# A change to a kernel

A Trainium2 kernel in raw Bass. Each change is traced through the code before it is run; then its result is given, and at the end why.

## The inputs

From the reference program:

~~~python
kernel_name = 'mk_adaln_attn_ffn_d1_seqx_r8_ce6c6a'
~~~

The reference program's inputs, by name, type and shape:

~~~text
x: float32 [32, 32, 512]
itok_B_0_15: int32 [32]
itok_B_78_3631: int32 [32]
L0_cond_weights: float32 [16, 32, 32]
L0_attn_Wq: float32 [512, 4096]
L0_attn_bq: float32 [4096]
L0_attn_Wk: float32 [512, 4096]
L0_attn_bk: float32 [4096]
L0_attn_Wv: float32 [512, 4096]
L0_attn_bv: float32 [4096]
L0_attn_Wo: float32 [4096, 512]
L0_attn_bo: float32 [512]
L0_attn_gq: float32 [4096]
L0_attn_gk: float32 [4096]
L0_cond2_log_dt: float32 [32]
L0_cond2_C: float32 [32, 64, 2]
L0_cond2_log_A_real: float32 [32, 64]
L0_cond2_A_imag: float32 [32, 64]
L0_cond2_D: float32 [32]
L0_ffn_gate: float32 [8, 16]
L0_ffn_kernel: float32 [512, 512]
L0_ffn_bias: float32 [512]
L0_ffn_lora_A: float32 [16, 32, 512]
L0_ffn_lora_B: float32 [16, 512, 32]
L0_ffn_lora_A_shared: float32 [32, 512]
L0_ffn_lora_B_shared: float32 [512, 32]
~~~

## The kernel

This version passes the check below. Parts that the changes do not touch are left out, as marked.

~~~python
import itertools
from contextlib import ExitStack
import concourse.bass as bass
from concourse import mybir
F32 = mybir.dt.float32
F32R = mybir.dt.float32r
I32 = mybir.dt.int32
ALU = mybir.AluOpType
ACT = mybir.ActivationFunctionType
AX_X = mybir.AxisListType.X
P = 128
BATCH, SEQ, FEAT = 32, 32, 512
TOK = BATCH * SEQ
HEADS, HD = 32, 128
INNER = HEADS * HD
KC = FEAT // P
G = TOK // P
MIX_ORDER = (0, 4, 1, 5, 2, 6, 3, 7)
BPG = P // SEQ
HALF = TOK // 2
QUAD = 4
NQ = HEADS // QUAD
NCOND, NLORA, RANK = 16, 16, 32
NSTATE = 64
CL, CA = 32, FEAT // 32
PADL = P + FEAT
# ... lines 27 to 38 left out
def build_program(nc, x, cond_idx, lengths, cond_w, wq, bq, wk, bk, wv, bv, wo, bo, gq, gk,
# ... lines 40 to 42 left out
    with ctx:
        def sb(name, shape, dt=F32, scope=ctx):
            return scope.enter_context(nc.sbuf_tensor(name, shape, dt))
        def sem(name):
            return ctx.enter_context(nc.semaphore(name))
# ... lines 48 to 61 left out
        gqk = sb("gqk", [P, HEADS])
        dqk = sb("dqk", [P, HEADS])
        inv_norm = sb("inv_norm", [P, G, 32])
        var_k = sb("var_k", [P, G, 32])
        var_q = sb("var_q", [P, G])
        row_max = sb("row_max", [P, QUAD * G])
        row_sum = sb("row_sum", [P, QUAD * G])
        row_inv = sb("row_inv", [P, QUAD * G])
# ... lines 70 to 75 stand in the diff
            return params[:, PARAM[name], :]
        def gap(kib):
            return (f"gap{next(gaps)}", [P, int(kib * KIB)], F32)
        gaps = itertools.count()
        (toep1,), (mix_hi, mix_lo) = overlay(
            [("toep1", [P, 16, 512], F32)],
            [("mix_hi", [P, KC, TOK], F32R), ("mix_lo", [P, KC, TOK], F32R)])
# ... lines 83 to 93 left out
        (mix_f,), (acc,) = overlay(
            [("mix_f", [P, KC, TOK], F32)],
            [("acc", [P, G, FEAT], F32)])
        (las_nat, las_t, lbs_nat, lbs_t, kzero), (sm_s, turns, prod), (y_tok, o_stage) = overlay(
            [("las_nat", [P, KC, 32], F32), ("las_t", [P, KC, RANK], F32),
             ("lbs_nat", [P, KC, RANK], F32), ("lbs_t", [P, KC, 32], F32), ("kzero", [32, P], F32)],
            [("sm_s", [P, QUAD, G, 32], F32), ("turns", [P, 16, 32], F32), ("prod", [P, 16, 32], F32)],
            [("y_tok", [P, 2, FEAT], F32), ("o_stage", [P, 2, FEAT], F32)])
# ... lines 102 to 107 stand in the diff
         (ffn_raw,),
         (t_hi, t_lo, w_raw0, w_hi0, w_lo0, w_raw1, w_hi1, w_lo1, qk_sb, sq, sumsq, bo_rows),
         (ffn_lo, ffn_hi, a_all, b_all, ax, fb_rows, mask, _, x2p, y_t, y_hi, y_lo),
# ... lines 111 to 116 stand in the diff
            [gap(16), ("a_turn", [P, G, KC, RANK], F32), ("b_turn", [P, G, KC, 32], F32)],
            [("ffn_raw", [P, KC, FEAT], F32)],
            [("t_hi", [P, KC, TOK], F32R), ("t_lo", [P, KC, TOK], F32R)] +
            [(f"w_{kind}{slot}", [P, n, 2 * HD], dt) for slot in range(2)
             for kind, n, dt in (("raw", 8, F32), ("hi", 7, F32R), ("lo", 7, F32R))] +
            [("qk_sb", [P, 2, 2, TOK], F32), ("sq", [P, 2, TOK], F32), ("sumsq", [P, 2, TOK], F32),
             ("bo_rows", [P, FEAT], F32)],
            [("ffn_lo", [P, KC, FEAT], F32R), ("ffn_hi", [P, KC, FEAT], F32R), ("a_all", [P, KC, G, 2 * RANK], F32),
# ... lines 125 to 134 left out
        def sm(name, lo=0, hi=P):
            return small[lo:hi, SM[name], :]
        x_in = [sem(f"x_in{n}") for n in range(4)]
        cond_in, prm_in, c_in, misc_in = sem("cond_in"), sem("prm_in"), sem("c_in"), sem("misc_in")
        c_dup = sem("c_dup")
        const_ok, sel_const = sem("const_ok"), sem("sel_const")
        condf_ok, hot_ok, mixt_ok = sem("condf_ok"), sem("hot_ok"), sem("mixt_ok")
        zero_ok = sem("zero_ok")
# ... lines 143 to 149 stand in the diff
        p1_mm, p2_mm, p3_mm, p4_mm, p5_mm, p6_mm, p7_mm = (sem(f"p{n}_mm") for n in range(1, 8))
        p1_ok, c11_ok, u2_ok, u3_ok, u4_ok, c12_ok, c22_ok, c21_ok = (
            sem(n) for n in ("p1_ok", "c11_ok", "u2_ok", "u3_ok", "u4_ok", "c12_ok", "c22_ok", "c21_ok"))
        q_sq, k_sq, q_ok, q_sum, k_sum = (sem(n) for n in ("q_sq", "k_sq", "q_ok", "q_sum", "k_sum"))
# ... lines 154 to 160 stand in the diff
        wvhi_ok, wvlo_ok, wohi_ok, wolo_ok = sem("wvhi_ok"), sem("wvlo_ok"), sem("wohi_ok"), sem("wolo_ok")
        v_mm, v_ok, pv_mm, ahi_ok, alo_ok = (sem(n) for n in ("v_mm", "v_ok", "pv_mm", "ahi_ok", "alo_ok"))
        wo_mm, acc_ok = sem("wo_mm"), sem("acc_ok")
        blocks_zero, soft, e_ok, p_ok = sem("blocks_zero"), sem("soft"), sem("e_ok"), sem("p_ok")
        toep_in0, toep_in1, ffn_in, bias_in = (sem(n) for n in ("toep_in0", "toep_in1", "ffn_in", "bias_in"))
        la_in, lb_in, gate_in, las_in, lbs_in = (sem(n) for n in ("la_in", "lb_in", "gate_in", "las_in", "lbs_in"))
        lora_tr, lora, turned, shared_out, lora_out = (sem(n) for n in ("lora_tr", "lora", "turned", "shared_out", "lora_out"))
        a_in, b_in, fhi_ok, flo_ok, yhi_ok, ylo_ok = (sem(n) for n in ("a_in", "b_in", "fhi_ok", "flo_ok", "yhi_ok", "ylo_ok"))
        mask_ok, x2p_ok, xt_mm = sem("mask_ok"), sem("x2p_ok"), sem("xt_mm")
        conv_mm, y_ok, ax_zero, ax_mm, ax_ok = (sem(n) for n in ("conv_mm", "y_ok", "ax_zero", "ax_mm", "ax_ok"))
        bias_ok = sem("bias_ok")
        turn_mm, yt_ok = sem("turn_mm"), sem("yt_ok")
        out_mm, out_ok = sem("out_mm"), sem("out_ok")
        out_dma = [sem("out_dma0"), sem("out_dma1")]
# ... lines 175 to 177 left out
        wv_cols = wv.rearrange("(c p) n -> p c n", p=P)
        wo_rows = wo.rearrange("(h d) n -> d h n", d=HD)
        def every_partition(ap, n, parts=P):
            return bass.AP(ap.tensor, 0, [[0, parts], [1, n]])
        def repeat(ap, axis, n):
            dims = [list(d) for d in ap.ap]
            dims.insert(axis, [0, n])
            return bass.AP(ap.tensor, ap.offset, dims)
# ... lines 186 to 194 left out
        def _(sp):
# ... lines 196 to 214 left out
            sp.wait_ge(tlo_ok, 4)
            sp.dma_start(acc[:], x_rows).then_inc(acc_in, 16)
            sp.wait_ge(lora_tr, 2)
            for c in range(KC):
                sp.dma_start(a_scr[:, c, :, 0:RANK], repeat(las_t[:, c, :], 1, G)).then_inc(shared_out, 16)
            for q in range(4):
                sp.dma_start(bs_scr.rearrange("r (c q o) -> q r c o", q=4, o=32)[q], lbs_t[quadrant(q)]).then_inc(shared_out, 16)
            sp.wait_ge(kzero_ok, 1)
            sp.dma_start(kpad[:, FEAT:], kzero[:, :]).then_inc(kpad_out, 16)
            with sp.Fori(3, HEADS // 2) as i:
# ... lines 225 to 232 stand in the diff
                sp.wait_ge(v_mm, t * G + G)
                load_v(t + 1)
                sp.wait_ge(wo_mm, t * G)
                load_o(t, wo_raw)
# ... lines 237 to 245 stand in the diff
            sp.wait_ge(tab_ok, 1)
            for c in range(KC):
                sp.dma_start(la_nat[quadrant(c)], lora_a[:, :, P * c:P * c + P].rearrange("n r f -> r n f")).then_inc(la_in, 16)
            load_pair(4)
            sp.wait_ge(kern_mm, 1)
            for c in range(KC):
# ... lines 252 to 255 left out
            sp.dma_start(kpad[:, 0:FEAT].rearrange("h (a c) -> a h c", a=CA), k_sb[:]).then_inc(kpad_out, 16)
            sp.wait_ge(v_mm, G * NQ)
            load_o(NQ - 1, wv_raw)
            sp.wait_ge(kpad_out, 32)
            sp.dma_start(toep1[:], bass.AP(kpad.tensor, 16 * PADL, [[1, P], [PADL, 16], [1, 512]])).then_inc(toep_in1, 16)
# ... lines 261 to 274 stand in the diff
            for k in range(2):
                lo = 2 * RANK * k
                sp.dma_start(b_all[lo:lo + RANK], bass.AP(bs_scr.tensor, 0, [[FEAT, RANK], [0, G // 2], [1, FEAT]])).then_inc(b_in, 16)
                sp.dma_start(b_all[lo + RANK:lo + 2 * RANK], b_scr.rearrange("r (j k) o -> k r j o", k=2)[k]).then_inc(b_in, 16)
            sp.wait_ge(wo_mm, G * NQ)
            sp.dma_start(fb_rows[:], every_partition(ffn_b, FEAT)).then_inc(bias_in, 16)
            for g in range(G):
                sp.wait_ge(out_ok, g + 1)
                sp.dma_start(out_rows[g], o_stage[:, g % 2, :]).then_inc(out_dma[g % 2], 16)
            for n in range(2):
                sp.wait_ge(out_dma[n], 16 * G // 2)
# ... lines 286 to 291 stand in the diff
            pool.wait_ge(sel_const, 1)
            gp.memset(ident[:], 0.0).then_inc(const_ok, 1)
            pool.wait_ge(const_ok, 1)
            gp.affine_select(out=ident[:], in_=ident[:], compare_op=ALU.not_equal, fill=1.0, base=0,
                             pattern=[[-1, P]], channel_multiplier=1).then_inc(const_ok, 1)
            def combine(h, slot, count, early=False):
                def part(name):
                    return w_raw[slot][:, W[name] + 1, :]
                if early:
                    done, base = ws_start, h * 4
                else:
                    done, base = ws_ok, h * 4 - 8
                    pool.wait_ge(wlo_ok, h - 1)
                pool.wait_ge(w_in[slot], count)
                gp.tensor_tensor(part("s1"), part("k1"), part("k2"), ALU.add).then_inc(done, 1)
                gp.tensor_tensor(part("s3"), part("q1"), part("k1"), ALU.subtract).then_inc(done, 1)
                pool.wait_ge(done, base + 2)
                gp.tensor_tensor(part("s2"), part("s1"), part("q1"), ALU.subtract).then_inc(done, 1)
                pool.wait_ge(done, base + 3)
                gp.tensor_tensor(part("s4"), part("q2"), part("s2"), ALU.subtract).then_inc(done, 1)
            def token_sums(n):
                b11, b12, b21, b22 = (mix_f[:, chunks, HALF * i + P * n:HALF * i + P * n + P]
                                      for chunks in (slice(0, 2), slice(2, 4)) for i in range(2))
                pool.wait_ge(mixf_ok, n + 1)
                pool.wait_ge(mixhi_ok, 2 * n + 2)
                gp.tensor_tensor(b11, b12, b11, ALU.subtract).then_inc(t_ok, 1)
                pool.wait_ge(t_ok, 4 * n + 1)
                gp.tensor_tensor(b12, b22, b12, ALU.subtract).then_inc(t_ok, 1)
                pool.wait_ge(t_ok, 4 * n + 2)
                gp.tensor_tensor(b22, b22, b11, ALU.subtract).then_inc(t_ok, 1)
                pool.wait_ge(t_ok, 4 * n + 3)
                gp.tensor_tensor(b21, b21, b22, ALU.subtract).then_inc(t_ok, 1)
            combine(0, 0, 32, early=True)
            pool.wait_ge(c_in, 16)
            for part in range(2):
                src = prm_nat[:, 9, :].rearrange("h (n two) -> h n two", two=2)[:, :, part]
                gp.tensor_copy(prm_nat[:, 7 + part, :].rearrange("h (d n) -> h d n", d=2),
                               repeat(src, 1, 2)).then_inc(c_dup, 1)
            gp.memset(ones[:], 1.0).then_inc(const_ok, 1)
            combine(1, 1, 32, early=True)
            for n in range(3):
                token_sums(n)
# ... lines 334 to 336 left out
                ins.then_inc(ssm, 1)
                pool.wait_ge(ssm, count[0])
            pool.wait_ge(prm_ok, 1)
# ... lines 340 to 350 stand in the diff
                step(gp.tensor_scalar(k, k, -MAGIC, None, ALU.add))
# ... lines 352 to 357 stand in the diff
                    step(gp.tensor_scalar(poly, poly, coeff, None, ALU.add))
                step(gp.tensor_scalar(k, k, 127.0, None, ALU.add))
                step(gp.tensor_scalar(k.bitcast(I32), k, 8388608.0, None, ALU.mult))
                step(gp.tensor_tensor(x, poly, k, ALU.mult))
            combine(2, 0, 64)
            step(gp.tensor_copy(sm("dt"), sm("log_dt")))
            exp_in_place(sm("dt"), sm("t0"), sm("t1"))
            combine(3, 1, 64)
            step(gp.tensor_copy(sm("ea"), param("log_a")))
            exp_in_place(sm("ea"), sm("t0"), sm("t1"))
            combine(4, 0, 96)
            step(gp.tensor_tensor(sm("t0"), sm("ea"), sm("dt"), ALU.mult))
            step(gp.tensor_scalar(sm("xr"), sm("t0"), -1.0, None, ALU.mult))
            step(gp.tensor_tensor(sm("th"), param("a_im"), sm("dt"), ALU.mult))
# ... lines 372 to 391 stand in the diff
            pool.wait_ge(c21_ok, HEADS)
            gp.memset(p_blocks[:], 0.0).then_inc(blocks_zero, 1)
            pool.wait_ge(p_ok, 1)
# ... lines 395 to 404 left out
            step(gp.tensor_tensor(expo[:], repeat(mult[:, 0:48], 2, 32), repeat(sm("xr"), 1, 48), ALU.mult))
# ... lines 406 to 422 left out
            step(gp.tensor_scalar(sm("t0"), sm("ex"), 1.0, None, ALU.add))
            step(gp.tensor_tensor(sm("t0"), sm("t0"), sm("thx"), ALU.mult))
            step(gp.tensor_tensor(sm("er"), sm("t0"), cos_th, ALU.mult))
            step(gp.tensor_tensor(sm("t1"), sin_half, sin_half, ALU.mult))
            step(gp.tensor_scalar(sm("t1"), sm("t1"), -2.0, None, ALU.mult))
            step(gp.tensor_tensor(sm("er"), sm("er"), sm("t1"), ALU.add))
            step(gp.tensor_tensor(sm("ei"), sm("ex"), sin_th, ALU.mult))
            step(gp.tensor_tensor(sm("t0"), sm("ei"), param("a_im"), ALU.mult))
            step(gp.tensor_tensor(sm("t1"), sm("er"), sm("ea"), ALU.mult))
            step(gp.tensor_tensor(sm("nr"), sm("t0"), sm("t1"), ALU.subtract))
            step(gp.tensor_tensor(sm("t0"), sm("er"), param("a_im"), ALU.mult))
            step(gp.tensor_tensor(sm("t1"), sm("ei"), sm("ea"), ALU.mult))
# ... lines 435 to 439 left out
            step(gp.tensor_tensor(sm("t0"), param("c_re"), sm("nr"), ALU.mult))
            step(gp.tensor_tensor(sm("t1"), param("c_im"), sm("ni"), ALU.mult))
            step(gp.tensor_tensor(sm("cr2"), sm("t0"), sm("t1"), ALU.subtract))
            step(gp.tensor_tensor(sm("t0"), param("c_re"), sm("ni"), ALU.mult))
            step(gp.tensor_tensor(sm("t1"), param("c_im"), sm("nr"), ALU.mult))
# ... lines 445 to 497 left out
        def _(pe):
            mm = nc.tensor.matmul
            def product3(out, terms, close=True):
                last = None
                for n, (lh, ll, rh, rl) in enumerate(terms):
                    mm(out, lh, rh, start=(n == 0), stop=False)
                    mm(out, lh, rl, start=False, stop=False)
                    last = mm(out, ll, rh, start=False, stop=(close and n == len(terms) - 1))
# ... lines 506 to 508 left out
            for n in range(2):
                last = mm(bank(n), onehot[:].rearrange("n q b -> n (q b)"), cond_nat[:, 512 * n:512 * n + 512],
# ... lines 511 to 513 left out
            for n, g in enumerate(MIX_ORDER):
# ... lines 515 to 519 left out
                for c in range(KC):
                    last = mm(bank(2 + n % 6)[:, P * c:P * c + P], x_nat[:, g, P * c:P * c + P],
# ... lines 522 to 527 left out
            for n in range(9):
                last = nc.tensor.transpose(bank(1)[:, 32 * n:32 * n + 32], prm_nat[:, n, :], ident[0:32, 0:32])
# ... lines 530 to 532 left out
            def product(n, block, slot, hi, lo, chunks, tok):
                last = None
                for i, c in enumerate(chunks):
# ... lines 536 to 539 left out
                    last = mm(bank(n), wl, hi[:, c, tok], start=False, stop=(i == 1))
# ... lines 541 to 555 left out
            def head_scores(h, slot):
# ... lines 557 to 560 left out
                for g in range(G):
                    last = mm(bank(6, 1024)[:, P * g:P * g + P], qk_sb[:, slot, 0, P * g:P * g + P],
# ... lines 563 to 607 left out
            def attend(t, first=False):
                pe.wait_ge(p_ok, t + 1)
                pe.wait_ge(v_ok, t * G + G)
                for u in range(8):
# ... lines 612 to 614 left out
                    for g in range(4 * half, 4 * half + 4):
                        last = mm(bank(2 + u % 4)[:, P * (g % 4):P * (g % 4) + P],
                                  v_sb[:, g, HD * h:HD * h + HD], p_blocks[:, h, g, :], start=True, stop=True)
                    last.then_inc(pv_mm, 1)
            def project_group(t, g, free=True, hi=wo_hi, lo=wo_lo):
                if free:
                    pe.wait_ge(acc_ok, t * 8 + (g - 1))
                tok = slice(P * g, P * g + P)
# ... lines 623 to 637 left out
            for n in range(2):
                last = mm(bank(2 + n), ones[:, :], sumsq[:, 1, HALF * n:HALF * n + HALF], start=True, stop=True)
            last.then_inc(vk_mm, 1)
            pe.wait_ge(q_sum, HEADS - 1)
            for g in range(G):
                last = mm(bank(5)[:, g:g + 1], sumsq[:, 0, P * g:P * g + P], ones[:, 0:1], start=True, stop=True)
# ... lines 644 to 654 left out
            def quad(t):
                attend(t)
                pe.wait_ge(wvlo_ok, t + 2)
                for g in range(G):
                    value_group(t + 1, g)
                project(t)
# ... lines 661 to 664 left out
            for h in range(SEQ):
                last = mm(bank(0, 1024)[0:CA, CL * h:CL * h + CL], u_tab[:, :, h], expo[:, 0:CL, h],
# ... lines 667 to 677 left out
            def transpose_x2(g):
# ... lines 679 to 681 left out
                for c in range(KC):
                    last = nc.tensor.transpose(bank(2 + g % 4)[:, P * c:P * c + P], acc[:, g, P * c:P * c + P],
# ... lines 684 to 694 left out
            def convolve(u):
# ... lines 696 to 702 left out
                for c in range(KC):
                    for q in range(BPG):
                        ch = 4 * u + q
                        last = mm(bank(2 + u % 2)[quadrant(q), P * c:FEAT], x2p[:, ch, c, :],
# ... lines 707 to 709 left out
            def turn(u):
# ... lines 711 to 714 left out
                for c in range(KC):
                    last = nc.tensor.transpose(bank(4 + u % 2)[:, P * c:P * c + P], y_tok[:, u % 2, P * c:P * c + P],
# ... lines 717 to 724 left out
            def down(j):
                if j >= 2:
                    pe.wait_ge(ax_ok, 2 * (j - 1))
                for c in range(KC):
                    last = mm(bank(4 + j % 2, 256), a_all[:, c, 2 * j:2 * j + 2, :].rearrange("p g r -> p (g r)"),
# ... lines 730 to 751 left out
        def _(act):
            sc = nc.scalar
# ... lines 754 to 775 left out
            def mix_out(n):
                tok = slice(P * MIX_ORDER[n], P * MIX_ORDER[n] + P)
# ... lines 778 to 781 left out
                sc.activation(mix_hi[:, :, tok], src, ACT.Copy).then_inc(mixhi_ok, 1)
# ... lines 783 to 789 left out
            sc.activation(params[:].rearrange("p n h -> p (n h)"), bank(1, 288), ACT.Copy).then_inc(prm_ok, 1)
            def bias(name, h):
                return params[:, PARAM[name], bass.ds(here(h), 1)]
            def halves(n):
# ... lines 794 to 800 stand in the diff
                dst = scores[:].rearrange("p h g k -> p (h g k)")[:, bass.ds(here(h) * (G * 32), G * 32)]
                for b in range(BPG):
                    src = bank(6, 1024)[quadrant(b), :].rearrange("p (g k) -> p g k", g=G)[:, :, quadrant(b)]
                    last = sc.activation(dst[quadrant(b), :].rearrange("p (g k) -> p g k", g=G), src, ACT.Copy)
                last.then_inc(s_ok, 1)
            def square_k(h, slot):
                act.wait_ge(c21_ok, h + 1)
                if isinstance(h, int) and h == 0:
                    out = sumsq[:, 1, :]
                else:
                    out = sq[:, 1, :]
                    if not (isinstance(h, int) and h == 1):
                        act.wait_ge(k_sum, h - 1)
                sc.activation(out, qk_sb[:, slot, 1, :], ACT.Square).then_inc(k_sq, 1)
# ... lines 815 to 826 left out
            def head(h, slot, last_head=False):
                first = isinstance(h, int) and h == 0
                if not (isinstance(h, int) and h < 2):
                    extract(h - 2)
                act.wait_ge(p1_mm, h + 1)
                sc.activation(qk_sb[:, slot, 1, halves(0)], bank(0), ACT.Identity, bias=bias("bk", h)).then_inc(p1_ok, 1)
                if first:
                    for n in range(4):
                        t_hi_out(n)
                else:
                    square_k(h - 1, 1 - slot)
                if last_head:
                    split_v0()
                else:
                    split_next(h, slot)
                act.wait_ge(c11_ok, h + 1)
                act.wait_ge(c12_ok, h + 1)
                if first:
                    sc.activation(sumsq[:, 0, :], qk_sb[:, slot, 0, :], ACT.Square).then_inc(q_sq, 1)
                else:
                    if not (isinstance(h, int) and h < 2):
# ... lines 848 to 857 stand in the diff
                for j in range(2):
# ... lines 859 to 866 stand in the diff
            def exp_scores(t):
                act.wait_ge(soft, t * 6 + 3)
                sc.activation(sm_s[:], sm_s[:], ACT.Exp).then_inc(e_ok, 1)
            def attn_out(t, units=range(8)):
                for u in units:
                    h, half = u % QUAD, u // QUAD
                    act.wait_ge(pv_mm, t * 8 + (u + 1))
                    at = here(t * QUAD + h)
                    sc.activation(attn_hi[:, h, HALF * half:HALF * half + HALF], bank(2 + u % 4), ACT.Identity,
                                  bias=params[:, PARAM["bv"], bass.ds(at, 1)]).then_inc(ahi_ok, 1)
            def split_o(t, hi=wo_hi, raw=wo_raw):
                act.wait_ge(wo_in, t * 16 + 16)
                sc.activation(hi[:].rearrange("p h n -> p (h n)"), raw[:].rearrange("p h n -> p (h n)"),
                              ACT.Copy).then_inc(wohi_ok, 1)
            def split_v(t):
                act.wait_ge(wv_in, t * 16 + 16)
                act.wait_ge(v_mm, t * G)
                sc.activation(wv_hi[:].rearrange("p c n -> p (c n)"), wv_raw[:].rearrange("p c n -> p (c n)"),
# ... lines 885 to 919 stand in the diff
            act.wait_ge(kern_mm, 1)
            act.wait_ge(soft, 6 * 4 + 1)
            sc.activation(k_sb[:].rearrange("a h c -> a (h c)"), bank(0, 1024)[0:CA, :], ACT.Copy).then_inc(kern_ok, 1)
            with act.Fori(4, NQ - 2) as t:
                quad(t)
                split_v(t + 2)
            quad(NQ - 2)
# ... lines 927 to 929 left out
            def x2_out(g):
                act.wait_ge(xt_mm, g + 1)
                sc.activation(x2p[:, :, :, BPG * g:BPG * g + BPG].rearrange("p s c b -> p c b s"),
                              bank(2 + g % 4).rearrange("p (c b s) -> p c b s", c=KC, b=BPG), ACT.Copy).then_inc(x2p_ok, 1)
# ... lines 934 to 938 left out
            for u in range(8):
                act.wait_ge(turn_mm, u + 1)
                part = slice(4 * u, 4 * u + 4)
# ... lines 942 to 945 left out
        def _(dve):
# ... lines 947 to 953 left out
            def split_lo(h, slot):
                dve.wait_ge(whi_ok, h + 1)
                v.tensor_tensor(w_lo[slot][:].rearrange("p b n -> p (b n)"),
                                w_raw[slot][:, 1:8, :].rearrange("p b n -> p (b n)"),
                                w_hi[slot][:].rearrange("p b n -> p (b n)").bitcast(F32), ALU.subtract).then_inc(wlo_ok, 1)
# ... lines 959 to 962 left out
            for b in range(BPG):
                last = v.tensor_copy(mix_w[quadrant(b), :, quadrant(b)],
                                     mix_t[quadrant(b)].rearrange("p d (g b) -> p g d b", b=BPG)[:, :, :, b])
            last.then_inc(mixw_ok, 1)
            def mix_out(n):
                tok = slice(P * MIX_ORDER[n], P * MIX_ORDER[n] + P)
                src = bank(2 + n % 6).rearrange("p (c t) -> p c t", c=KC)
                dve.wait_ge(mixhi_ok, n + 1)
                v.tensor_tensor(mix_lo[:, :, tok], src, mix_hi[:, :, tok].bitcast(F32), ALU.subtract).then_inc(mixlo_ok, 1)
                if n % 2 == 0:
                    v.tensor_copy(mix_f[:, :, tok], src).then_inc(mixf_ok, 1)
            for n in range(4):
                mix_out(n)
            split_lo(0, 0)
            for n in range(4, G):
                mix_out(n)
# ... lines 979 to 985 stand in the diff
            def post(n, h, slot):
                q1, q2 = (qk_sb[:, slot, 0, halves(i)] for i in range(2))
                k1, k2 = (qk_sb[:, slot, 1, halves(i)] for i in range(2))
                if n == "c11":
                    dve.wait_ge(p1_ok, h + 1)
                    dve.wait_ge(p2_mm, h + 1)
                    v.scalar_tensor_tensor(q1, bank(5), dqk[:, bass.ds(h, 1)], k1, ALU.add, ALU.add).then_inc(c11_ok, 1)
                elif n == "u2":
                    dve.wait_ge(c11_ok, h + 1)
                    dve.wait_ge(p6_mm, h + 1)
                    v.tensor_tensor(k1, bank(1), k1, ALU.add).then_inc(u2_ok, 1)
                elif n == "u4":
                    dve.wait_ge(u2_ok, h + 1)
                    dve.wait_ge(p5_mm, h + 1)
                    v.tensor_tensor(k2, bank(2), k1, ALU.add).then_inc(u4_ok, 1)
                elif n == "c12":
                    dve.wait_ge(u4_ok, h + 1)
                    dve.wait_ge(p3_mm, h + 1)
                    v.scalar_tensor_tensor(q2, bank(3), dqk[:, bass.ds(h, 1)], k2, ALU.add, ALU.add).then_inc(c12_ok, 1)
                elif n == "c22":
                    dve.wait_ge(c12_ok, h + 1)
                    dve.wait_ge(p7_mm, h + 1)
                    v.tensor_tensor(k2, bank(4), k2, ALU.add).then_inc(c22_ok, 1)
                elif n == "u3":
                    dve.wait_ge(u4_ok, h + 1)
                    v.tensor_tensor(k1, bank(4), k1, ALU.add).then_inc(u3_ok, 1)
                else:
                    dve.wait_ge(u3_ok, h + 1)
                    dve.wait_ge(p4_mm, h + 1)
                    v.tensor_tensor(k1, bank(1), k1, ALU.add).then_inc(c21_ok, 1)
            def add_squares(m, h, done, total):
                dve.wait_ge(done, h + 1)
# ... lines 1018 to 1053 stand in the diff
            dve.wait_ge(lbs_in, 16)
            v.transpose(lbs_t[:], lbs_nat[:]).then_inc(lora_tr, 1)
            with dve.Fori(1, HEADS // 2 - 1) as i:
                for j in range(2):
                    head(i * 2 + j, j)
            head(HEADS - 2, 0)
            head(HEADS - 1, 1, last_head=True)
# ... lines 1061 to 1064 left out
            for b in range(BPG):
                src = bank(2, 1024)[quadrant(b), :].rearrange("p (g k) -> p g k", g=G)[:, :, quadrant(b)]
                v.tensor_scalar(var_k[quadrant(b)], src, 1.0 / INNER, RMS_EPS, ALU.mult, ALU.add).then_inc(var_ok, 1)
            dve.wait_ge(vq_mm, 1)
            v.tensor_scalar(var_q[:], bank(5, G), 1.0 / INNER, RMS_EPS, ALU.mult, ALU.add).then_inc(var_ok, 1)
# ... lines 1070 to 1086 left out
            def soft_max(t):
# ... lines 1088 to 1091 left out
                dve.wait_ge(soft, t * 6 + 1)
                v.tensor_reduce(row_max[:], flat(sm_s), AX_X, ALU.max).then_inc(soft, 1)
                dve.wait_ge(soft, t * 6 + 2)
                v.tensor_tensor(flat(sm_s), flat(sm_s), repeat(row_max[:], 2, 32), ALU.subtract).then_inc(soft, 1)
            def soft_norm(t):
                dve.wait_ge(e_ok, t + 1)
                v.tensor_reduce(row_sum[:], flat(sm_s), AX_X, ALU.add).then_inc(soft, 1)
                dve.wait_ge(soft, t * 6 + 4)
                v.reciprocal(row_inv[:], row_sum[:]).then_inc(soft, 1)
                dve.wait_ge(soft, t * 6 + 5)
                v.tensor_tensor(flat(sm_s), flat(sm_s), repeat(row_inv[:], 2, 32), ALU.mult).then_inc(soft, 1)
                dve.wait_ge(soft, t * 6 + 6)
                dve.wait_ge(pv_mm, t * 8) if not isinstance(t, int) or t > 0 else None
                for b in range(BPG):
                    last = v.transpose(p_blocks[quadrant(b), :, :, quadrant(b)].rearrange("p h g q -> p (h g) q"),
                                       sm_s[quadrant(b)].rearrange("p h g k -> p (h g) k"))
                last.then_inc(p_ok, 1)
# ... lines 1109 to 1114 stand in the diff
                    tok = slice(HALF * half, HALF * half + HALF)
                    dve.wait_ge(ahi_ok, t * 8 + (u + 1))
                    v.scalar_tensor_tensor(attn_lo[:, h, tok], bank(2 + u % 4),
                                           params[:, PARAM["bv"], bass.ds(t * QUAD + h, 1)],
                                           attn_hi[:, h, tok].bitcast(F32), ALU.add, ALU.subtract).then_inc(alo_ok, 1)
            def split_o(t, hi=wo_hi, lo=wo_lo, raw=wo_raw):
                dve.wait_ge(wohi_ok, t + 1)
                v.tensor_tensor(lo[:].rearrange("p h n -> p (h n)"), raw[:].rearrange("p h n -> p (h n)"),
                                hi[:].rearrange("p h n -> p (h n)").bitcast(F32), ALU.subtract).then_inc(wolo_ok, 1)
            def accumulate(t, groups, first=False):
                for g in groups:
                    dve.wait_ge(wo_mm, t * 8 + (g + 1))
                    if not first:
# ... lines 1128 to 1137 stand in the diff
                accumulate(t, (0, 1, 2), first)
                for c in range(KC):
                    if split:
# ... lines 1141 to 1147 stand in the diff
            quad(NQ - 2, split=False)
            attn_out(NQ - 1, range(4))
            split_o(NQ - 1, hi=wv_hi, lo=wv_lo, raw=wv_raw)
            attn_out(NQ - 1, range(4, 8))
# ... lines 1152 to 1156 left out
            v.tensor_tensor(ffn_lo[:].rearrange("p c n -> p (c n)"), ffn_raw[:].rearrange("p c n -> p (c n)"),
                            ffn_hi[:].rearrange("p c n -> p (c n)").bitcast(F32), ALU.subtract).then_inc(flo_ok, 1)
            dve.wait_ge(mask_ok, 2)
            def y_low(u):
                dve.wait_ge(yt_ok, u + 1)
                part = slice(4 * u, 4 * u + 4)
                v.tensor_tensor(y_lo[:, :, :, part], bank(4 + u % 2).rearrange("p (c s b) -> p c b s", c=KC, s=4),
                                y_hi[:, :, :, part].bitcast(F32), ALU.subtract).then_inc(ylo_ok, 1)
# ... lines 1165 to 1197 left out
def kernel(**inputs):
# ... lines 1199 to 1203 left out
    for name, key, shape, dt in _INS:
        arrays[f"in_{name}"] = np.ascontiguousarray(inputs[key]).reshape(shape)
        args[name] = nc.dram_tensor(f"in_{name}", shape, dt, kind="ExternalInput").ap()
    for name, shape in (("a_scr", (P, KC, G, 2 * RANK)), ("b_scr", (RANK, G, FEAT)), ("bs_scr", (RANK, FEAT))):
        args[name] = nc.dram_tensor(f"{name}_dram", shape, F32, kind="Internal").ap()
    args["kpad"] = nc.dram_tensor("kpad_dram", (SEQ, PADL), F32, kind="Internal").ap()
    args["out"] = nc.dram_tensor("out_dram", (TOK, FEAT), F32, kind="ExternalOutput").ap()
# ... lines 1211 to 1213 left out
~~~

## The check

Each version is built for the chip and then run in the instruction-level simulator with its race detector on. The run must end, and the outputs must be finite and agree with the reference within bounds. A version can fail by a data race, a semaphore race, a deadlock, NaN or inf, wrong values, a read of memory that it has not written, or a refusal by the build. The simulator fills memory that was never written with NaN and refuses most reads of bytes that still belong to an earlier tile.

## Change 1, to the kernel above

~~~diff
--- before.py
+++ after.py
@@ -70,6 +70,7 @@
         len_col = sb("len_col", [P, 1])
         len_row_i = sb("len_row_i", [P, 1], I32)
         d_rows = sb("d_rows", [CA, 32])
+        probe = sb("probe", [P, 1])
         gate_b = sb("gate_b", [P, G, NLORA])
         PARAM = dict(bq=0, bk=1, gq=2, gk=3, bv=4, log_a=5, a_im=6, c_re=7, c_im=8)
         def param(name):
@@ -102,6 +103,7 @@
         u_tab = prod
         ((_, x_nat),
          (wo_raw, _, wv_raw),
+         (_, wv_raw1),
          (_, ang, expo, mult, quarter, quarter_pi),
          (_, la_nat, lb_nat),
          (_, a_turn, b_turn),
@@ -111,6 +113,7 @@
          (wo_lo, wo_hi, _, wv_lo, wv_hi, v_sb, p_blocks, attn_hi, attn_lo)) = overlay(
             [gap(76), ("x_nat", [P, G, FEAT], F32)],
             [("wo_raw", [P, QUAD, FEAT], F32), gap(24), ("wv_raw", [P, KC, 512], F32)],
+            [gap(8), ("wv_raw1", [P, KC, 512], F32)],
             [gap(16), ("ang", [P, 67, 32], F32), ("expo", [P, 48, 32], F32), ("mult", [P, 67], F32),
              ("quarter", [P, 67], F32), ("quarter_pi", [P, 67], F32)],
             [gap(16), ("la_nat", [P, NLORA, P], F32), ("lb_nat", [P, KC, NLORA, RANK], F32)],
@@ -143,7 +146,7 @@
         prm_mm, prm_ok = sem("prm_mm"), sem("prm_ok")
         mixw_mm, mixw_ok = sem("mixw_mm"), sem("mixw_ok")
         mix_mm, mixhi_ok, mixlo_ok, mixf_ok = (sem(n) for n in ("mix_mm", "mixhi_ok", "mixlo_ok", "mixf_ok"))
-        t_ok, thi_ok, tlo_ok = sem("t_ok"), sem("thi_ok"), sem("tlo_ok")
+        t_ok, t3_ok, thi_ok, tlo_ok = sem("t_ok"), sem("t3_ok"), sem("thi_ok"), sem("tlo_ok")
         gqk_ok = sem("gqk_ok")
         w_in = [sem("w_in0"), sem("w_in1")]
         ws_start, ws_ok, whi_ok, wlo_ok = (sem(n) for n in ("ws_start", "ws_ok", "whi_ok", "wlo_ok"))
@@ -154,7 +157,8 @@
         s_mm, s_ok = sem("s_mm"), sem("s_ok")
         ssm, ang_ok, fn_ok, tab_ok = (sem(n) for n in ("ssm", "ang_ok", "fn_ok", "tab_ok"))
         kern_mm, kern_ok, kern_d, kpad_out = sem("kern_mm"), sem("kern_ok"), sem("kern_d"), sem("kpad_out")
-        kzero_ok, d_zero = sem("kzero_ok"), sem("d_zero")
+        kzero_ok, d_zero, probe_ok = sem("kzero_ok"), sem("d_zero"), sem("probe_ok")
+        probe_done = sem("probe_done")
         vk_mm, vq_mm, var_ok, std_ok, norm = (sem(n) for n in ("vk_mm", "vq_mm", "var_ok", "std_ok", "norm"))
         bo_in, acc_in, acc_set = sem("bo_in"), sem("acc_in"), sem("acc_set")
         wv_in, wo_in = sem("wv_in"), sem("wo_in")
@@ -225,8 +229,8 @@
                 for j in range(2):
                     sp.wait_ge(wlo_ok, i * 2 + (j - 1))
                     load_qk(i * 2 + j, j)
-            def load_v(t):
-                sp.dma_start(wv_raw[:], wv_cols[:, :, bass.ds(t * 512, 512)]).then_inc(wv_in, 16)
+            def load_v(t, tile=wv_raw):
+                sp.dma_start(tile[:], wv_cols[:, :, bass.ds(t * 512, 512)]).then_inc(wv_in, 16)
             def load_o(t, tile):
                 sp.dma_start(tile[:], wo_rows[:, bass.ds(t * QUAD, QUAD), :]).then_inc(wo_in, 16)
             def load_pair(t):
@@ -237,9 +241,8 @@
             sp.wait_ge(wlo_ok, HEADS - 1)
             load_v(0)
             sp.wait_ge(p4_mm, HEADS)
+            load_v(1, wv_raw1)
             load_o(0, wo_raw)
-            sp.wait_ge(v_mm, G)
-            load_v(1)
             load_pair(1)
             load_pair(2)
             load_pair(3)
@@ -261,14 +264,14 @@
             sp.wait_ge(wo_mm, G * (NQ - 1))
             sp.dma_start(ffn_raw[:], ffn_w.rearrange("(c p) n -> p c n", p=P)).then_inc(ffn_in, 16)
             sp.wait_ge(turned, 2)
+            sp.wait_ge(soft, 6 * (NQ - 1) + 1)
+            sp.dma_start(toep0[:], bass.AP(kpad.tensor, 0, [[1, P], [PADL, 16], [1, 512]])).then_inc(toep_in0, 16)
             for c in range(KC):
                 for q in range(4):
                     sp.dma_start(a_scr[quadrant(q), c, :, RANK:], a_turn[quadrant(c), :, q, :]).then_inc(lora_out, 16)
             for q in range(4):
                 sp.dma_start(b_scr.rearrange("r g (c q o) -> q r (g c) o", q=4, o=32)[q],
                              b_turn[quadrant(q)].rearrange("r g c o -> r (g c) o")).then_inc(lora_out, 16)
-            sp.wait_ge(soft, 6 * (NQ - 1) + 1)
-            sp.dma_start(toep0[:], bass.AP(kpad.tensor, 0, [[1, P], [PADL, 16], [1, 512]])).then_inc(toep_in0, 16)
             sp.wait_ge(shared_out, 16 * 8)
             sp.wait_ge(lora_out, 16 * 20)
             sp.dma_start(a_all[:].rearrange("p c g r -> p (c g r)"), a_scr.rearrange("p c g r -> p (c g r)")).then_inc(a_in, 16)
@@ -286,6 +289,7 @@
         @block.gpsimd
         def _(pool):
             gp = nc.gpsimd
+            gp.memset(probe[:], 1.0).then_inc(probe_ok, 1)
             gp.memset(d_rows[:], 0.0).then_inc(d_zero, 1)
             gp.iota(cond_no[:], [[0, 1]], base=0, channel_multiplier=1,
                     allow_small_or_imprecise_dtypes=True).then_inc(sel_const, 1)
@@ -340,11 +344,13 @@
             gp.tensor_tensor(dqk[:], param("bq"), param("bk"), ALU.subtract).then_inc(gqk_ok, 1)
             step(gp.tensor_tensor(gqk[:], param("gq"), param("gk"), ALU.mult))
             gp.tensor_scalar(gqk[:], gqk[:], 2.0, None, ALU.mult).then_inc(gqk_ok, 1)
-            token_sums(3)
             pool.wait_ge(misc_in, 48)
             step(gp.tensor_copy(len_col[:], len_row_i[:]))
             gp.memset(kzero[:], 0.0).then_inc(kzero_ok, 1)
             def exp_in_place(x, k, poly):
+                exp_reduce(x, k, poly)
+                exp_series(x, k, poly)
+            def exp_reduce(x, k, poly):
                 step(gp.tensor_scalar(x, x, 88.0, -87.0, ALU.min, ALU.max))
                 step(gp.tensor_scalar(k, x, 1.4426950408889634, None, ALU.mult))
                 step(gp.tensor_scalar(k, k, MAGIC, None, ALU.add))
@@ -352,6 +358,7 @@
                 for part in (LN2_HI, LN2_LO):
                     step(gp.tensor_scalar(poly, k, -part, None, ALU.mult))
                     step(gp.tensor_tensor(x, x, poly, ALU.add))
+            def exp_series(x, k, poly):
                 step(gp.tensor_scalar(poly, x, EXP_COEFFS[0], EXP_COEFFS[1], ALU.mult, ALU.add))
                 for coeff in EXP_COEFFS[2:]:
                     step(gp.tensor_tensor(poly, poly, x, ALU.mult))
@@ -372,20 +379,22 @@
             step(gp.tensor_tensor(sm("t0"), sm("ea"), sm("ea"), ALU.mult))
             step(gp.tensor_tensor(sm("t1"), param("a_im"), param("a_im"), ALU.mult))
             step(gp.tensor_tensor(sm("den"), sm("t0"), sm("t1"), ALU.add))
+            combine(5, 1, 96)
             step(gp.memset(sm("t2"), -1.0))
             step(gp.tensor_tensor(sm("rden"), sm("den"), sm("t2"), ALU.pow))
+            combine(6, 0, 128)
             step(gp.tensor_copy(sm("ex"), sm("xr")))
-            combine(5, 1, 96)
-            exp_in_place(sm("ex"), sm("t0"), sm("t1"))
-            combine(6, 0, 128)
+            exp_reduce(sm("ex"), sm("t0"), sm("t1"))
+            combine(7, 1, 128)
+            exp_series(sm("ex"), sm("t0"), sm("t1"))
+            combine(8, 0, 160)
             pool.wait_ge(bo_in, 16)
             pool.wait_ge(acc_in, 16)
-            for n in range(2):
-                gp.tensor_tensor(acc[:, 4 * n:4 * n + 4, :], acc[:, 4 * n:4 * n + 4, :], repeat(bo_rows[:], 1, 4),
-                                 ALU.add).then_inc(acc_set, 1)
-                combine(7 + n, 1 - n, 128 + 32 * n)
-            combine(9, 1, 160)
-            with pool.Fori(5, HEADS // 2) as i:
+            for g in range(G):
+                gp.tensor_tensor(acc[:, g, :], acc[:, g, :], bo_rows[:], ALU.add).then_inc(acc_set, 1)
+                combine(9 + g, (g + 1) % 2, 32 * ((9 + g) // 2) + 32)
+            combine(17, 1, 288)
+            with pool.Fori(9, HEADS // 2) as i:
                 for j in range(2):
                     combine(i * 2 + j, j, i * 32 + 32)
             pool.wait_ge(p4_mm, HEADS)
@@ -794,7 +803,8 @@
                 return slice(HALF * n, HALF * n + HALF)
             def t_hi_out(n):
                 chunks, tok = ((slice(0, 2), 0), (slice(0, 2), 1), (slice(2, 4), 1), (slice(2, 4), 0))[n]
-                act.wait_ge(t_ok, 13 + n)
+                act.wait_ge(t_ok, 9 + n)
+                act.wait_ge(t3_ok, n + 1)
                 sc.activation(t_hi[:, chunks, halves(tok)], mix_f[:, chunks, halves(tok)], ACT.Copy).then_inc(thi_ok, 1)
             def extract(h):
                 act.wait_ge(s_mm, h + 1)
@@ -848,10 +858,11 @@
                         act.wait_ge(q_sum, h - 1)
                     sc.activation(sq[:, 0, :], qk_sb[:, slot, 0, :], ACT.Square).then_inc(q_sq, 1)
                 act.wait_ge(q_sq, h + 1)
+                if first:
+                    act.wait_ge(gqk_ok, 2)
                 at = here(h)
                 sc.activation(qk_sb[:, slot, 0, :], qk_sb[:, slot, 0, :], ACT.Copy,
                               scale=gqk[:, bass.ds(at, 1)]).then_inc(q_ok, 1)
-            act.wait_ge(gqk_ok, 2)
             head(0, 0)
             head(1, 1)
             with act.Fori(1, HEADS // 2 - 1) as i:
@@ -859,8 +870,8 @@
                     head(i * 2 + j, j)
             head(HEADS - 2, 0)
             head(HEADS - 1, 1, last_head=True)
+            extract(HEADS - 2)
             square_k(HEADS - 1, 1)
-            extract(HEADS - 2)
             def value_out(t, g):
                 act.wait_ge(v_mm, t * G + (g + 1))
                 sc.activation(v_sb[:, g, :], bank(g % 2), ACT.Copy).then_inc(v_ok, 1)
@@ -885,35 +896,42 @@
                               ACT.Copy).then_inc(wvhi_ok, 1)
             value_out(0, 0)
             extract(HEADS - 1)
-            value_out(0, 1)
+            act.wait_ge(probe_ok, 1)
+            sc.activation(probe[:], probe[:], ACT.Sqrt).then_inc(probe_done, 1)
             act.wait_ge(norm, 1)
             sc.activation(var_k[:], inv_norm[:], ACT.Sqrt).then_inc(std_ok, 1)
-            for g in range(2, 6):
+            act.wait_ge(probe_done, 1)
+            sc.activation(probe[:], probe[:], ACT.Exp).then_inc(probe_done, 1)
+            for g in range(1, 4):
                 value_out(0, g)
             exp_scores(0)
-            for g in range(6, G):
+            for g in range(4, G):
                 value_out(0, g)
-            def quad(t, tables=False, first=False):
-                attn_out(t, range(4))
-                if first:
-                    split_v(1)
-                attn_out(t, range(4, 8))
+            act.wait_ge(wv_in, 32)
+            act.wait_ge(v_mm, G)
+            sc.activation(wv_hi[:].rearrange("p c n -> p (c n)"), wv_raw1[:].rearrange("p c n -> p (c n)"),
+                          ACT.Copy).then_inc(wvhi_ok, 1)
+            def tables():
+                act.wait_ge(ang_ok, 1)
+                sc.activation(sm("thx"), sm("xr"), ACT.Tanh, scale=0.5).then_inc(fn_ok, 1)
+                sc.activation(ang[:], ang[:], ACT.Sin).then_inc(fn_ok, 1)
+                sc.activation(expo[:], expo[:], ACT.Exp).then_inc(fn_ok, 1)
+            def quad(t):
+                attn_out(t)
+                if isinstance(t, int) and t == 0:
+                    act.wait_ge(wvlo_ok, 2)
                 split_o(t)
                 for g in range(5):
                     value_out(t + 1, g)
-                if tables:
-                    act.wait_ge(ang_ok, 1)
-                    sc.activation(sm("thx"), sm("xr"), ACT.Tanh, scale=0.5).then_inc(fn_ok, 1)
-                    sc.activation(ang[:], ang[:], ACT.Sin).then_inc(fn_ok, 1)
-                    sc.activation(expo[:], expo[:], ACT.Exp).then_inc(fn_ok, 1)
                 exp_scores(t + 1)
                 for g in range(5, G):
                     value_out(t + 1, g)
-            quad(0, first=True)
+            quad(0)
             split_v(2)
             quad(1)
             split_v(3)
-            quad(2, tables=True)
+            quad(2)
+            tables()
             split_v(4)
             quad(3)
             split_v(5)
@@ -979,7 +997,17 @@
             def halves(n):
                 return slice(HALF * n, HALF * n + HALF)
             CH1, CH2 = slice(0, 2), slice(2, 4)
-            for n, (chunks, tok) in enumerate(((CH1, 0), (CH1, 1), (CH2, 1), (CH2, 0))):
+            b11, b12, b21, b22 = (mix_f[:, chunks, HALF * n + 3 * P:HALF * n + HALF] for chunks in (CH1, CH2) for n in range(2))
+            dve.wait_ge(mixf_ok, 4)
+            dve.wait_ge(mixhi_ok, G)
+            v.tensor_tensor(b11, b12, b11, ALU.subtract).then_inc(t3_ok, 1)
+            dve.wait_ge(t3_ok, 1)
+            v.tensor_tensor(b12, b22, b12, ALU.subtract).then_inc(t3_ok, 1)
+            v.tensor_tensor(b22, b22, b11, ALU.subtract).then_inc(t3_ok, 1)
+            dve.wait_ge(t3_ok, 3)
+            v.tensor_tensor(b21, b21, b22, ALU.subtract).then_inc(t3_ok, 1)
+            def t_low(n):
+                chunks, tok = ((CH1, 0), (CH1, 1), (CH2, 1), (CH2, 0))[n]
                 dve.wait_ge(thi_ok, n + 1)
                 v.tensor_tensor(t_lo[:, chunks, halves(tok)], mix_f[:, chunks, halves(tok)],
                                 t_hi[:, chunks, halves(tok)].bitcast(F32), ALU.subtract).then_inc(tlo_ok, 1)
@@ -1018,36 +1046,39 @@
                 if not (isinstance(h, int) and h == 1):
                     dve.wait_ge(total, h - 1)
                 v.tensor_tensor(sumsq[:, m, :], sumsq[:, m, :], sq[:, m, :], ALU.add).then_inc(total, 1)
-            def split_v(t, parts=(0, 1, 2, 3)):
+            def split_v(t, parts=(0, 1, 2, 3), raw=wv_raw):
                 if 0 in parts:
                     dve.wait_ge(wvhi_ok, t + 1)
                 for c in parts:
-                    last = v.tensor_tensor(wv_lo[:, c, :], wv_raw[:, c, :], wv_hi[:, c, :].bitcast(F32), ALU.subtract)
+                    last = v.tensor_tensor(wv_lo[:, c, :], raw[:, c, :], wv_hi[:, c, :].bitcast(F32), ALU.subtract)
                 if KC - 1 in parts:
                     last.then_inc(wvlo_ok, 1)
             def head(h, slot, last_head=False):
-                first = isinstance(h, int) and h == 0
-                if not first:
-                    post("c21", h - 1, 1 - slot)
-                    if not (isinstance(h, int) and h == 1):
-                        add_squares(0, h - 1, q_sq, q_sum)
+                post("c21", h - 1, 1 - slot)
+                if not (isinstance(h, int) and h == 1):
+                    add_squares(0, h - 1, q_sq, q_sum)
                 post("c11", h, slot)
                 post("u2", h, slot)
                 post("u4", h, slot)
-                if not first:
-                    if not (isinstance(h, int) and h == 1):
-                        add_squares(1, h - 1, k_sq, k_sum)
+                if not (isinstance(h, int) and h == 1):
+                    add_squares(1, h - 1, k_sq, k_sum)
                 post("c12", h, slot)
                 if last_head:
                     split_v(0)
                 else:
-                    if not first:
-                        dve.wait_ge(p4_mm, h)
+                    dve.wait_ge(p4_mm, h)
                     split_lo(h + 1, 1 - slot)
                 post("c22", h, slot)
                 post("u3", h, slot)
-            dve.wait_ge(gqk_ok, 2)
-            head(0, 0)
+            for n in range(3):
+                t_low(n)
+            dve.wait_ge(gqk_ok, 1)
+            post("c11", 0, 0)
+            t_low(3)
+            post("u2", 0, 0)
+            split_lo(1, 1)
+            for part in ("u4", "c12", "c22", "u3"):
+                post(part, 0, 0)
             head(1, 1)
             dve.wait_ge(las_in, 16 * 4)
             v.transpose(las_t[:], las_nat[:]).then_inc(lora_tr, 1)
@@ -1109,6 +1140,7 @@
             soft_max(0)
             dve.wait_ge(blocks_zero, 1)
             soft_norm(0)
+            split_v(1, raw=wv_raw1)
             def attn_out(t, units=range(8)):
                 for u in units:
                     h, half = u % QUAD, u // QUAD
@@ -1128,10 +1160,7 @@
                         dve.wait_ge(acc_ok, t * 8 + (g - 7))
                     v.tensor_tensor(acc[:, g, :], bank(6 + g % 2), acc[:, g, :], ALU.add).then_inc(acc_ok, 1)
             def quad(t, first=False, split=True):
-                attn_out(t, range(4))
-                if first:
-                    split_v(1)
-                attn_out(t, range(4, 8))
+                attn_out(t)
                 split_o(t)
                 soft_max(t + 1)
                 soft_norm(t + 1)
@@ -1141,7 +1170,7 @@
                         split_v(t + 2, (c,))
                     accumulate(t, (3 + c,), first)
                 accumulate(t, (7,), first)
-            dve.wait_ge(acc_set, 2)
+            dve.wait_ge(acc_set, G)
             quad(0, first=True)
             with dve.Fori(1, NQ - 2) as t:
                 quad(t)
~~~

### Trace

1. The diff in order.
 - New `probe` tile, [P,1].
 - New overlay entry `wv_raw1`: 8 KiB after `gap(8)`, so bytes 8-16 KiB of that region.
 - New semaphores `t3_ok`, `probe_ok`, `probe_done`.
 - SP: `load_v` takes a tile. `load_v(1, wv_raw1)` moves ahead of `load_o(0, wo_raw)`, and its `sp.wait_ge(v_mm, G)` goes. The `toep0` load moves ahead of the `lora_out` copies.
 - Pool: probe memset; `token_sums(3)` removed; exp split in two; combines moved; the bias add runs in 8 pieces with combines 9 to 16, then 17, and the loop starts at 9.
 - ACT: `t_hi_out` waits change; `gqk_ok` wait moves; `extract(30)` and `square_k(31)` swap; probe Sqrt and Exp; `value_out` order; V split 1 reads `wv_raw1`; `tables()` moves after `quad(2)`.
 - DVE: token sums 3, `t_low`, an unrolled head 0, `split_v(1, raw=wv_raw1)` after `soft_norm(0)`, and `acc_set` reaching G.

2. Token sums. Pool keeps n=0..2, giving `t_ok` 12. `t_hi_out(n)` waits `t_ok` 9+n and `t3_ok` n+1. Piece n=2 increments `t_ok` to 9, 10, 11, 12 as b11, b12, b22, b21 finish. `t_hi_out` takes (CH1,0), (CH1,1), (CH2,1), (CH2,0), the same order. The DVE columns are 384:512 of each half, which Pool no longer touches. Is b22's read of b11 ordered? `dve.wait_ge(t3_ok, 1)` stands before it. Does b12's write meet b22's? They are different tiles. `dve.wait_ge(t3_ok, 3)` covers b21. `mixf_ok` 4 and `mixhi_ok` 8 cover the inputs. The arithmetic is unchanged.

3. Combine counts. The old rule for h is 32*(h//2)+32: h=7 gives 128, h=8 gives 160. For g=0, h=9, slot 1, count 160; for g=7, h=16, slot 0, count 288; h=17 gives 288. The loop starts at i=9, h=18, count 320. No head is skipped or repeated, and `base` follows h. `acc_set` reaches 8 and DVE waits for G=8. exp's temporaries t0 and t1 are untouched by combine.

4. Head 0 on DVE. `post("c11")` needs `dqk`, the first increment of `gqk_ok`; 1 suffices. `gqk` feeds only ACT's scale, which still waits for 2 when `first`. The order t_low(0..2), c11, t_low(3) needs `thi_ok` 4, and ACT issues `t_hi_out` after `p1_ok` 1 without needing c11. No cycle appears. `head(1,1)` now carries no `first` branch, and its h==1 conditions remain.

5. ACT's moved `gqk_ok` wait had another effect: Pool reaches `gqk_ok` only after `prm_ok`. It therefore ordered ACT's write of `params` before ACT's own `bias("bk", 0)` read. Now `act.wait_ge(p1_mm, 1)` stands between them. Whether PE waits for `prm_ok` before p1 is in left-out lines. Bank 1 must be freed for p6, but where that wait sits is not printed. This stays a possible unordered read, undecided.

6. Probe. The Pool memset increments `probe_ok`; ACT waits for it, runs Sqrt of 1.0, waits `probe_done` 1, then runs Exp. The values are finite and nothing else reads them. The tile is 4 bytes per partition.

7. `wv_raw1` placement. `wo_raw` is 0-8 KiB and `t_hi` is 0-16, so the new tile covers `t_hi` chunks 2 and 3. The load follows `sp.wait_ge(p4_mm, HEADS)`, the guard `wo_raw` already uses for the other half; c21 consumes p4 last. What else is at 8-16? The last layout starts `wo_lo, wo_hi`, so `wo_hi` probably sits there. Its first write is ACT `split_o(0)`, now behind `act.wait_ge(wvlo_ok, 2)`, which follows DVE's last read of `wv_raw1`. That closes the reuse.

8. Is there a deadlock around V split 1? ACT finishes `value_out(0, 7)`, waits `wv_in` 32 and `v_mm` 8, and increments `wvhi_ok` to 2. DVE after `soft_norm(0)` waits for `wvhi_ok` 2, writes `wv_lo` and gives `wvlo_ok` 2. `exp_scores(0)` precedes this on ACT, so `e_ok` is available to DVE. PE has finished reading `wv_hi` and `wv_lo`, by `v_mm` 8. It proceeds.

9. The completion semaphore of the V loads. `load_v(0)` and `load_v(1, wv_raw1)` both do `.then_inc(wv_in, 16)`. ACT's `split_v0`, called in head 31, needs the first load; its body is left out, but `split_v` waits `t * 16 + 16`, which is 16 for t=0. Before the change `sp.wait_ge(v_mm, G)` separated the loads: `v_mm` 8 cannot come before V split 0, hence not before the wait for 16. Now only `p4_mm` 32 separates them.

10. Does `p4_mm` 32 imply that ACT has passed `wv_in` 16? In head 31 ACT does `p1_ok`, `square_k(30)`, then `split_v0`. DVE does c11, u2, u4, c12 and only then `split_v(0)`, which waits for `wvhi_ok`. The p4 product goes to bank 1, whose previous content is released by `u2_ok`, before both V splits. The scores of head 30 need `q_ok` 31 and `c21_ok` 31, also earlier. No printed consumer edge leads from the V split to p4 of head 31; the PE lines are partly left out.

11. Then SP may issue load 1 while load 0 is still in flight and ACT is still at 16. The Trainium skill's DMA page says that two DMAs in flight sharing one semaphore can fill the count together, and that completion is not FIFO per issuing engine. So 16 can be made of parts of both, with `wv_raw` partly stale. In a typical timing load 0 has about two heads to finish, so values would be right; the ordering, however, is missing. Compare `wo_in`: load 1 of O follows `wo_mm` 8, and the `w_in` loads use a semaphore per slot.

12. Remaining places. `load_v(2)` waits `v_mm` 16, after the wait for 32. The `toep0` load still follows `kpad_out` 32 and `soft` 43; the LoRA copies only start later, and nothing before `soft` 43 needs them in the printed lines. `extract(30)` before `square_k(31)` needs `s_mm` 31 only. `tables()` after `quad(2)` still precedes the `kern_mm` wait.

13. Weighing. The sums, counts and `wv_raw1` reuse hold. Two orderings weakened: the `params` bias read, decided by unseen PE lines, and `wv_in`, where the removed `v_mm` wait was the printed separator. The second is the stronger finding, and a race detector is expected to report it as a wait that different increments can meet.

Verdict before the run: it fails with a semaphore race (chance of passing: 38 in 100).

### Result

The version failed with a semaphore race.

~~~text
SemaphoreRace: SP (I-121) increments semaphore 176:wv_in from 16 to 32 and is not ordered after Activation (I-3350)'s wait for it >= 16, which can be met by SP (I-119) (incremented it to 16) and also by this update: on hardware the wait may pass after either.
~~~

## Trying a fix

Steps 9 to 11 found it: SP (I-121) is `load_v(1, wv_raw1)`, SP (I-119) is `load_v(0)`, and Activation (I-3350) is the first V split's wait for `wv_in` 16. SP must see load 0 complete before issuing load 1; that needs no left-out consumer line.

~~~diff
--- before.py
+++ after.py
@@ -242,4 +242,5 @@
             load_v(0)
             sp.wait_ge(p4_mm, HEADS)
+            sp.wait_ge(wv_in, 16)
             load_v(1, wv_raw1)
             load_o(0, wo_raw)
~~~

Load 1's increment becomes ordered after the 16 that the first V split counts, so that wait cannot be met by parts of both loads. SP issued load 0 itself, so the new wait can always end, and the later counts 32 and 48 stay. `load_v(2)` still follows `v_mm` 16, behind the wait for 32. Risk remains in faults that the first one hid: the `params` read, and `value_out(0, 1)` now behind `norm`. Chance of passing: 80 in 100.

The patched version passed the check.

The run confirms that ordering load 1 after load 0's full count removes the race, and no second fault showed; the patched version was not run on a chip. The patch cures the fault. It gives up the overlap of the two V loads, and SP also holds `load_o(0, wo_raw)` until load 0 has landed. That the wait for 16 is the first V split's is likely, its body being left out. A separate semaphore for load 1, with the counts of the later waits lowered to match, would by the same rule also remove the race and keep the overlap.

## Why change 1 failed

The deciding rule, from the message and the tools, is that a further update which could also meet a wait must be ordered after that wait, or after the updates it counts. Before the change `v_mm` 8 gave this: the first value products need the split V weights.

A chip is exposed too, by the DMA page that step 11 names, if load 0 is still in flight. This kernel was not run on a chip.

The trace in hindsight. The verdict before the run was right. Steps 9 to 11 decided it, by the cause the message names. Step 2 has a false phrase: "They are different tiles"; `b11`, `b12`, `b21` and `b22` are all slices of `mix_f`, over separate chunks or columns, so the writes of `b12` and `b22` do not meet. The counts recomputed (160, 288, 320, `t_ok` 9 to 12, `soft` 43) agree.

Step 5 rested on left-out PE lines. The patched version keeps the moved `gqk_ok` wait, so the check finds no race there. Step 7 guessed the place of `wo_hi`; the pass raises no objection to the `wv_raw1` overlay. Steps 9 and 10 relied partly on the unseen `split_v0` and PE bodies; the message bears out their conclusion. Step 10 puts `u2_ok` of head 31 before both V splits, but the printed lines show that order only on DVE: ACT calls `split_v0` before its waits for `c11_ok` and `c12_ok`. What holds is that `u2_ok` does not need either split, which is enough for the conclusion. The two-heads timing in step 11 is an estimate, not run.

To carry over. When a load is prefetched into a second buffer and the wait that separated it from the previous load goes, check whether both still increment one semaphore, and whether a remaining wait proves that the earlier load has landed in full or that its consumer has passed its count.
